# A change to a kernel

A Trainium2 kernel in raw Bass. Each change is traced through the code before it is run; then its result is given, and at the end why.

## The inputs

From the reference program:

~~~python
kernel_name = 'mk_gnn_resnorm_d4_gnn_r32_1eed57'
~~~

The reference program's inputs, by name, type and shape:

~~~text
x: float32 [50000, 128]
src: int32 [100000]
dst: int32 [100000]
L0_gnn_W1: float32 [128, 256]
L0_gnn_b1: float32 [256]
L0_gnn_W2: float32 [256, 128]
L0_gnn_b2: float32 [128]
L1_gnn_ws0: float32 [128, 256]
L1_gnn_wn0: float32 [128, 256]
L1_gnn_b0: float32 [256]
L1_gnn_ws1: float32 [256, 256]
L1_gnn_wn1: float32 [256, 256]
L1_gnn_b1: float32 [256]
L1_gnn_ws2: float32 [256, 128]
L1_gnn_wn2: float32 [256, 128]
L1_gnn_b2: float32 [128]
L2_gnn_W_msg: float32 [128, 128]
L2_gnn_b_msg: float32 [128]
L2_gnn_W_att: float32 [256, 1]
L2_gnn_b_att: float32 [1]
L2_gnn_W_ih: float32 [384, 128]
L2_gnn_b_ih: float32 [384]
L2_gnn_W_hh: float32 [384, 128]
L2_gnn_b_hh: float32 [384]
L2_gnn_gamma: float32 [128]
L2_gnn_beta: float32 [128]
L3_gnn_W_neigh: float32 [128, 128]
L3_gnn_b_neigh: float32 [128]
L3_gnn_W_self: float32 [128, 128]
L3_gnn_b_self: float32 [128]
~~~

## The kernel

This version passes the check below. Parts that the changes do not touch are left out, as marked.

~~~python
import math
from contextlib import ExitStack
import concourse.bass as bass
from concourse import mybir
F32 = mybir.dt.float32
F32R = mybir.dt.float32r
BF16 = mybir.dt.bfloat16
I32 = mybir.dt.int32
U32 = mybir.dt.uint32
ALU = mybir.AluOpType
ACT = mybir.ActivationFunctionType
AX_X = mybir.AxisListType.X
P = 128
D = 128
HID = 256
NODES = 50000
EDGES = 100000
BLK = 4
# ... lines 19 to 42 left out
AHEAD = 11
# ... lines 44 to 49 left out
KEEP = 4
# ... lines 51 to 127 left out
def build_program(nc, x, src, dst, w1, b1, w2, b2, ws0, wn0, sb0, ws1, wn1, sb1, ws2, wn2, sb2,
# ... lines 129 to 139 left out
    t_h = dram("t_h", (2 * NPAD, HID))
# ... lines 141 to 150 left out
    sums_by_width = {w: dram(f"sums_{w}", (NPAD + 2 * P, w)) for w in (D, MW, HID)}
# ... lines 152 to 174 left out
    w1_s = sb("w1_s", [P, HID])
# ... lines 176 to 178 left out
    ws0_s = sb("ws0_s", [P, HID])
    wn0_s = sb("wn0_s", [P, HID])
    sb0_r = sb("sb0_r", [P, 2, HID])
    ws1_s = sb("ws1_s", [P, 2, HID])
    wn1_s = sb("wn1_s", [P, 2, HID])
    sb1_c = sb("sb1_c", [P, 2])
    wuv_s = sb("wuv_s", [P, 2, HID])
# ... lines 186 to 199 left out
    bank = [top.enter_context(nc.psum_tensor(f"bank{i}", [P, 512], F32)) for i in range(8)]
# ... lines 201 to 211 left out
        def sem(self, name):
            self.own_sems.append(nc.alloc_semaphore(f"{self.name}_{name}"))
            return self.own_sems[-1]
        def sems(self, name, n=2):
            return [self.sem(f"{name}{u}") for u in range(n)]
    def weight_loads():
# ... lines 218 to 221 left out
        loads = [
# ... lines 223 to 226 left out
            (wuv_s[:, :, 0:D], ws2.rearrange("(k p) f -> p k f", p=P)),
            (wuv_s[:, :, D:HID], wn2.rearrange("(k p) f -> p k f", p=P)),
# ... lines 229 to 238 left out
        for k in range(2):
            loads += [(sb0_r[:, k, :], row(sb0, HID)), (bm_r[:, k, 0:D], row(b_msg, D)),
                      (bm_r[:, k, D:D + 1], row(b_att, 1))]
        return loads
    def sort_and_scale():
        with ExitStack() as ctx:
# ... lines 245 to 278 left out
            xin = [tmp(f"x{u}", [P, GRP]) for u in range(AHEAD)]
            made, padded, got, weighted = sem("made"), sem("padded"), sem("got"), sem("weights")
            chain, cast, marked = sem("chain"), sem("cast"), sem("marked")
            turned, kept, zeroed = sem("turned"), sem("kept"), sem("zeroed")
# ... lines 283 to 319 left out
            def _(sp):
                def load_rows(t):
                    if t == T - 1:
                        sp.dma_start(xin[t % AHEAD][0:LASTP, :],
                                     x[(T - 1) * GRP:NODES, :].rearrange("(p b) f -> p (b f)", b=BLK))\
                          .then_inc(loaded[t % AHEAD], 16)
                    else:
                        sp.dma_start(xin[t % AHEAD][:, :], group_of(x[0:(T - 1) * GRP, :], t))\
# ... lines 328 to 344 left out
                for t in range(T):
                    sp.wait_ge(scaled, t + 1)
                    sp.dma_start(group_of(t_x0[0:NPAD, :], t), xin[t % AHEAD][:, :])\
# ... lines 348 to 358 left out
            def _(pe):
                pe.wait_ge(made, MADE)
                for n in range(4):
                    pe.matmul(bank[4 + n][:, :], zeros[:, 0:P], zeros[:, :], start=True, stop=False,
                              skip_group_check=True)
# ... lines 364 to 371 left out
                pe.wait_ge(kept, 4)
                for n in range(2):
                    pe.matmul(bank[2 + n][:, :], zeros[:, 0:P], zeros[:, :], start=True, stop=False,
                              skip_group_check=True)
                pe.wait_ge(parted, 1)
                pe.matmul(bank[0][:, 0:COLS], ones[:, :], part[:, :], start=True, stop=True).then_inc(started, 1)
                def shift_piece(i):
                    pe.wait_ge(cummed, i + 1)
                    a, b = PIECES[i]
                    pe.matmul(bank[1][:, a:b], below[:, :], cum[:, a + 1:b + 1, BLK - 1], start=True, stop=False,
                              skip_group_check=True)
                    pe.matmul(bank[1][:, a:b], corner[:, :], cum[:, a:b, BLK - 1], start=False, stop=True,
                              skip_group_check=True).then_inc(shifted, 1)
                for n in range(ROUNDS):
# ... lines 386 to 388 left out
                    for c0 in range(n * PACK, min(n * PACK + PACK, EC)):
                        to, off = max(first_slot(c0), 0), first_slot(c0)
                        while to < min(off + OFFS, SLOTS):
                            upto = min(off + OFFS, SLOTS, (to // P + 1) * P)
                            last = pe.matmul(
# ... lines 394 to 397 left out
                                start=False, stop=False, skip_group_check=True)
                            to = upto
                        to, off = max(first_cell(c0), 0), first_cell(c0)
                        while to < min(off + CELLS, T * BLK):
                            upto = min(off + CELLS, T * BLK, (to // 256 + 1) * 256)
                            last = pe.matmul(
# ... lines 404 to 406 left out
                                start=False, stop=False, skip_group_check=True)
# ... lines 408 to 420 left out
            def _(act):
                act.wait_ge(turned, 1)
                act.activation(s_t[:, LEAD:LEAD + 512], bank[0][:, :], ACT.Copy).then_inc(kept, 1)
                act.activation(s_t[:, LEAD + 512:CW], bank[1][:, 0:CW - LEAD - 512], ACT.Copy).then_inc(kept, 1)
# ... lines 425 to 429 left out
                for t in range(T):
# ... lines 431 to 434 left out
                    for b in range(BLK):
                        f = slice(b * D, (b + 1) * D)
                        last = act.activation(xin[t % AHEAD][:, f], xin[t % AHEAD][:, f], ACT.Copy,
# ... lines 438 to 443 left out
            def _(dve):
# ... lines 445 to 483 left out
                dve.tensor_copy(d_t[:, LEAD:LEAD + 512], bank[2][:, :]).then_inc(kept, 1)
# ... lines 485 to 501 left out
                dve.tensor_tensor(above[:, :], d[:, :], bound[:, :], ALU.is_ge).then_inc(kept, 1)
                dve.wait_ge(kept, 4)
# ... lines 504 to 676 left out
    class EdgeRows:
        def __init__(self, ph, table, width, split=False):
# ... lines 679 to 723 left out
        def take_hi(self, act, q):
# ... lines 725 to 727 left out
            act.activation(self.hi[:, a:b, :], self.rows[:, a:b, :], ACT.Copy).then_inc(self.split, 1)
# ... lines 729 to 751 left out
        def sum_by_feature(self, pe, q, banks, close=True):
            todo = pieces(q.r, not (isinstance(q.t, int) and q.t >= T // SG * SG))
            for h, to in enumerate(banks):
                for i, (k, a, b, off) in enumerate(todo):
                    sources = ((self.hi, k), (self.lo, k)) if self.halves else ((self.rows, self.ring(q) + k),)
                    for s, (part, at) in enumerate(sources):
                        last = pe.matmul(to[:, a:b], part[:, at, h * P:(h + 1) * P],
                                         self.onehot[:, k, off:off + b - a], start=(i + s == 0),
                                         stop=(close and i + 1 == len(todo) and s + 1 == len(sources)),
                                         skip_group_check=True)
# ... lines 762 to 875 left out
    def kept_slab(kept, q):
        return kept[:, bass.ds(q.use(KEEP) * GRP, GRP)]
# ... lines 878 to 914 left out
    def general_sums(table, width, kind="rows"):
        JUNK = NPAD + P
        sums = sums_by_width[width]
        with ExitStack() as ctx:
# ... lines 919 to 936 left out
            parted, added, copied = ph.sem("parted"), ph.sem("added"), ph.sem("copied")
# ... lines 938 to 941 left out
            def _(sp):
# ... lines 943 to 958 left out
                sp.wait_ge(added, 16 * EC)
# ... lines 960 to 973 left out
            def _(pool):
# ... lines 975 to 984 left out
                with pool.Fori(0, EC) as c:
# ... lines 986 to 997 left out
                    pool.indirect_dma_start(
                        out=sums, out_offset=bass.IndirectOffsetOnAxis(ap=to_now[:, :], axis=0),
                        in_=part[:, :], in_offset=None, compute_op=ALU.add).then_inc(added, 16)
# ... lines 1001 to 1017 left out
            def _(dve):
# ... lines 1019 to 1027 left out
                with dve.Fori(0, EC) as c:
# ... lines 1029 to 1033 left out
                    dve.wait_ge(added, c * 16)
# ... lines 1035 to 1059 left out
    def scale_degrees():
        with ExitStack() as ctx:
# ... lines 1062 to 1067 left out
            turned, kept, link = ph.sem("turned"), ph.sem("kept"), ph.sem("link")
            block = ctx.enter_context(nc.Block())
            @block.sync
            def _(sp):
                sp.dma_start(deg[:, :], deg_d).then_inc(got, 16)
                sp.wait_ge(made, 2)
                sp.dma_start(dinv_d, root[:, :]).then_inc(kept, 16)
                sp.dma_start(inv_d, b[:, :]).then_inc(kept, 16)
                sp.wait_ge(kept, 32)
# ... lines 1077 to 1112 left out
    def scale_x():
        with ExitStack() as ctx:
            ph = Phase(ctx, "sx")
            xin, xout = ph.pair("in", [P, GRP], n=4), ph.pair("out", [P, GRP], n=4)
# ... lines 1117 to 1119 left out
            def _(sp):
                over_groups(sp, [(0, lambda q: load_x(sp, q, xin, loaded, scaled)),
# ... lines 1122 to 1125 left out
            def _(act):
                def scale(q):
# ... lines 1128 to 1130 left out
                    for b in range(BLK):
                        last = act.activation(xout[q.r][:, b * D:(b + 1) * D], xin[q.r][:, b * D:(b + 1) * D],
                                              ACT.Copy, scale=col(dinv_n, q.t * BLK + b))
# ... lines 1134 to 1143 left out
    def gcn_first():
        with ExitStack() as ctx:
            ph = Phase(ctx, "g1")
            e = EdgeRows(ph, t_x0, D, split=True)
            own_rows, xin = ph.pair("own", [P, GRP]), ph.pair("x", [P, GRP])
            scale_row = ph.pair("scale", [P, GRP])
            agg = ph.pair("agg", [P, GRP])
            hid = ph.pair("hid", [P, 2, GRP])
            hout, rout = ph.pair("hout", [P, GRP]), ph.pair("rout", [P, GRP])
# ... lines 1153 to 1161 left out
            def _(sp):
                over_groups(sp, [
                    (0, lambda q: load(sp, q, own_rows[q.u][:, :], own_group(t_x0, q.t), loaded[q.u], e.summed)),
                    (1, lambda q: load(sp, q, scale_row[q.u][:, :], row_of(dinv_d, q.t), loaded_s[q.u], agged)),
                    (6, lambda q: load_x(sp, q, xin, loaded_x, rested)),
                    (7, lambda q: store(sp, q, group_of(t_h0[0:NPAD, :], q.t), hout[q.u][:, :], scaled, st_h)),
                    (8, lambda q: store(sp, q, group_of(r1, q.t), rout[q.u][:, :], rested, st_r))])
                all_stored(sp, st_h, st_r)
            @block.tensor
            def _(pe):
                def sums(q):
# ... lines 1173 to 1177 left out
                    for b in range(BLK):
                        last = pe.matmul(nodes(bank[q.u])[:, b, :], own_rows[q.u][:, b * D:(b + 1) * D],
                                         id_own1[:, :], start=False, stop=(b == BLK - 1),
                                         skip_group_check=True)
# ... lines 1182 to 1190 left out
                def down(q):
# ... lines 1192 to 1194 left out
                    for b in range(BLK):
                        for h in range(2):
                            last = pe.matmul(bank[4 + q.u][:, b * D:(b + 1) * D],
                                             hid[q.u][:, h, b * P:(b + 1) * P], w2_s[:, h, :],
                                             start=(h == 0), stop=(h == 1), skip_group_check=True)
# ... lines 1200 to 1202 left out
            def _(act):
                def relu(q):
# ... lines 1205 to 1207 left out
                    for h in range(2):
                        last = act.activation(hid[q.u][:, h, :], bank[2 + 4 * q.u + h][:, :], ACT.Relu,
                                              bias=b1_c[:, h:h + 1])
                    last.then_inc(relued, 1)
                def scale(q):
# ... lines 1213 to 1216 left out
                    for b in range(BLK):
                        last = act.activation(hout[q.u][:, b * D:(b + 1) * D],
                                              bank[4 + q.u][:, b * D:(b + 1) * D], ACT.Copy,
# ... lines 1220 to 1223 left out
            def _(dve):
# ... lines 1225 to 1231 left out
                def rest(q):
# ... lines 1233 to 1236 left out
                    for b in range(BLK):
                        f = slice(b * D, (b + 1) * D)
                        last = dve.scalar_tensor_tensor(out=rout[q.u][:, f], in0=hout[q.u][:, f],
                                                        scalar=col(dinv2_n, q.t * BLK + b),
                                                        in1=xin[q.u][:, f], op0=ALU.mult, op1=ALU.add)
                    last.then_inc(link, 1)
                    dve.wait_ge(link, q.t + 1)
                    dve.tensor_tensor(rout[q.u][:, :], rout[q.u][:, :],
# ... lines 1245 to 1247 left out
    def gcn_second():
        with ExitStack() as ctx:
# ... lines 1250 to 1255 left out
            loaded, added, stored = ph.sems("loaded", 4), ph.sem("added"), ph.sems("stored", 4)
# ... lines 1257 to 1263 left out
            def _(sp):
                over_groups(sp, [
                    (3, lambda q: load(sp, q, rest[q.r][:, :], group_of(r1, q.t), loaded[q.r], added, 4)),
# ... lines 1267 to 1295 left out
            def _(act):
                def hold(q):
# ... lines 1298 to 1300 left out
                    act.activation(planes(agg[q.u]), nodes(bank[q.u]), ACT.Copy).then_inc(held, 1)
                def weight(q):
                    act.wait_ge(turned, q.t + 1)
                    if not is_first(q.t):
                        act.wait_ge(added, q.t - 1)
                    for b in range(BLK):
                        last = act.activation(scaled[q.u][:, b * D:(b + 1) * D],
                                              bank[2 + q.u][:, b * D:(b + 1) * D], ACT.Copy,
# ... lines 1309 to 1315 left out
                def catch(q):
# ... lines 1317 to 1319 left out
                    act.activation(xt[q.u][:, :], bank[4 + q.u][:, :], ACT.Copy).then_inc(caught, 1)
                over_groups(act, [(7, catch), (2, hold), (4, lambda q: ln.root(act, q)), (3, weight), (5, apply)])
            @block.vector
            def _(dve):
                def add(q):
# ... lines 1325 to 1328 left out
                    dve.tensor_tensor(z[q.r][:, :], scaled[q.u][:, :], rest[q.r][:, :], ALU.add)\
                       .then_inc(added, 1)
                    dve.wait_ge(added, q.t + 1)
                    ln.take_stats(dve, q, z[q.r])
                e.on_vector(dve, [(0, lambda q: e.prepare(dve, q)), (4, lambda q: ln.invert(dve, q)), (3, add)])
    def sage_first():
        with ExitStack() as ctx:
# ... lines 1336 to 1341 left out
            pre, hout = ph.pair("pre", [P, BLK * HID]), ph.pair("hout", [P, BLK * HID], n=4)
# ... lines 1343 to 1356 left out
                                        caught, st_t))])
                all_stored(sp, stored, st_t)
            @block.tensor
            def _(pe):
                def sums(q):
                    e.fetched(pe, q)
                    if not is_first(q.t):
                        pe.wait_ge(agged, q.t - 1)
                    e.sum_by_feature(pe, q, [bank[q.u]]).then_inc(e.summed, 1)
                def dense(q):
                    pe.wait_ge(agged, q.t + 1)
                    if not is_first(q.t):
                        pe.wait_ge(biased, q.t - 1)
                    for b in range(BLK):
                        to = bank[4 + 2 * q.u + b // 2][:, (b % 2) * HID:(b % 2 + 1) * HID]
                        pe.matmul(to, xt[q.r][:, b * P:(b + 1) * P], ws0_s[:, :], start=True, stop=False,
                                  skip_group_check=True)
                        last = pe.matmul(to, agg[q.u][:, b * P:(b + 1) * P], wn0_s[:, :], start=False,
                                         stop=True, skip_group_check=True)
                    last.then_inc(hidden, 1)
                def cross(q):
                    pe.wait_ge(relued, q.t + 1)
                    if not (isinstance(q.t, int) and q.t < 1):
                        pe.wait_ge(caught, q.t)
                    for h in range(2):
                        for b in range(BLK):
                            last = pe.transpose(bank[2 + h][:, b * P:(b + 1) * P],
                                                hout[q.r][:, b * HID + h * P:b * HID + (h + 1) * P], ident[:, :])
                    last.then_inc(crossed, 1)
                over_groups(pe, [(1, sums), (3, dense), (6, cross)])
            @block.scalar
            def _(act):
                def relu(q):
                    act.wait_ge(biased, q.t + 1)
                    if not is_first(q.t, 4):
                        act.wait_ge(stored[q.r], q.m * 16)
                        act.wait_ge(crossed, q.t - 3)
                    act.activation(hout[q.r][:, :], pre[q.u][:, :], ACT.Relu).then_inc(relued, 1)
                def catch(q):
                    act.wait_ge(crossed, q.t + 1)
                    if not is_first(q.t):
                        act.wait_ge(st_t[q.u], q.n * 16)
                    for h in range(2):
                        last = act.activation(ht[q.u][:, h, :], bank[2 + h][:, :], ACT.Copy)
                    last.then_inc(caught, 1)
                over_groups(act, [(7, catch), (5, relu), (0, lambda q: e.take_hi(act, q))])
            @block.vector
            def _(dve):
                def mean(q):
                    dve.wait_ge(loaded[q.r], q.m * 16 + 16)
                    dve.wait_ge(e.summed, q.t + 1)
                    if not is_first(q.t):
                        dve.wait_ge(hidden, q.t - 1)
                    dve.scalar_tensor_tensor(out=planes(agg[q.u]), in0=planes(xt[q.r]), scalar=own[:, 0:1],
                                             in1=nodes(bank[q.u]), op0=ALU.mult, op1=ALU.add)\
                       .then_inc(link, 1)
                    dve.wait_ge(link, q.t + 1)
                    dve.wait_ge(loaded_s[q.u], q.n * 16 + 16)
                    dve.tensor_tensor(agg[q.u][:, :], agg[q.u][:, :], scale_row[q.u][:, :], ALU.mult)\
                       .then_inc(agged, 1)
                def bias(q):
                    dve.wait_ge(hidden, q.t + 1)
                    if not is_first(q.t):
                        dve.wait_ge(relued, q.t - 1)
                    for i in range(2):
                        last = dve.tensor_tensor(pre[q.u][:, i * 512:(i + 1) * 512], bank[4 + 2 * q.u + i][:, :],
                                                 sb0_r[:, :, :].rearrange("p b f -> p (b f)"), ALU.add)
                    last.then_inc(biased, 1)
                e.on_vector(dve, [(2, mean), (4, bias), (0, lambda q: e.prepare_split(dve, q))])
    def sage_second():
        with ExitStack() as ctx:
            ph = Phase(ctx, "s2")
            e = EdgeRows(ph, t_h, HID, split=True)
            scale_row = ph.pair("scale", [P, GRP])
            xin = ph.pair("x", [P, GRP])
            ht, agg = ph.pair("ht", [P, 2, GRP], n=4), ph.pair("agg", [P, 2, GRP])
            hid = ph.pair("hid", [P, 2, GRP])
            vout, rout = ph.pair("vout", [P, GRP]), ph.pair("rout", [P, GRP])
            loaded, loaded_s, loaded_x = ph.sems("loaded", 4), ph.sems("loaded_s"), ph.sems("loaded_x")
            agged, link, link2 = ph.sem("agged"), ph.sem("link"), ph.sem("link2")
            hidden, relued, lowered = ph.sem("hidden"), ph.sem("relued"), ph.sem("lowered")
# ... lines 1438 to 1443 stand in the diff
            @block.sync
            def _(sp):
                def loads(q):
                    load(sp, q, ht[q.r][:, :, :].rearrange("p h g -> p (h g)"), slab_of(htt, q.t), loaded[q.r],
                         hidden, 4)
                    load(sp, q, scale_row[q.u][:, :], row_of(inv_d, q.t), loaded_s[q.u], agged)
                over_groups(sp, [
                    (0, loads),
                    (2, lambda q: load(sp, q, xin[q.u][:, :], own_group(t_x1, q.t), loaded_x[q.u],
                                       rested)),
                    (3, lambda q: store(sp, q, group_of(t_v[0:NPAD, :], q.t), vout[q.u][:, :], kept, st_v)),
                    (3, lambda q: store(sp, q, group_of(r2, q.t), rout[q.u][:, :], rested, st_r))])
                all_stored(sp, st_v, st_r)
            @block.tensor
            def _(pe):
                def sums(q):
                    e.fetched(pe, q)
                    if not is_first(q.t):
                        pe.wait_ge(agged, q.t - 1)
                    e.sum_by_feature(pe, q, [bank[2 * q.u], bank[2 * q.u + 1]]).then_inc(e.summed, 1)
                def across(q):
                    pe.wait_ge(agged, q.t + 1)
                    if not (isinstance(q.t, int) and q.t < 1):
                        pe.wait_ge(relued, q.t)
                    for o in range(2):
                        for k, (w, r) in enumerate(((ws1_s, ht[q.r]), (wn1_s, agg[q.u]))):
                            for h in range(2):
                                last = pe.matmul(bank[4 + o][:, :], w[:, h, o * P:(o + 1) * P], r[:, h, :],
                                                 start=(k + h == 0), stop=(k + h == 2))
                    last.then_inc(hidden, 1)
                def down(q):
                    pe.wait_ge(relued, q.t + 1)
# ... lines 1476 to 1488 stand in the diff
            def _(act):
                def relu(q):
                    act.wait_ge(hidden, q.t + 1)
                    if not is_first(q.t):
                        act.wait_ge(lowered, q.t - 1)
                    for h in range(2):
                        last = act.activation(hid[q.u][:, h, :], bank[4 + h][:, :], ACT.Relu,
                                              bias=sb1_c[:, h:h + 1])
                    last.then_inc(relued, 1)
                def keep(q):
                    act.wait_ge(lowered, q.t + 1)
# ... lines 1500 to 1506 stand in the diff
                def mean(q):
                    dve.wait_ge(loaded[q.r], q.m * 16 + 16)
                    dve.wait_ge(e.summed, q.t + 1)
                    if not is_first(q.t):
                        dve.wait_ge(hidden, q.t - 1)
                    for h in range(2):
                        last = dve.scalar_tensor_tensor(out=planes(agg[q.u][:, h, :]), in0=planes(ht[q.r][:, h, :]),
                                                        scalar=own[:, 0:1], in1=nodes(bank[2 * q.u + h]),
                                                        op0=ALU.mult, op1=ALU.add)
                    last.then_inc(link, 1)
                    dve.wait_ge(link, q.t + 1)
                    dve.wait_ge(loaded_s[q.u], q.n * 16 + 16)
                    for h in range(2):
                        last = dve.tensor_tensor(agg[q.u][:, h, :], agg[q.u][:, h, :], scale_row[q.u][:, :],
                                                 ALU.mult)
                    last.then_inc(agged, 1)
                def rest(q):
                    dve.wait_ge(lowered, q.t + 1)
# ... lines 1525 to 1531 stand in the diff
                                      sb2_r[:, :, :].rearrange("p b f -> p (b f)"), ALU.add)\
                       .then_inc(link2, 1)
                    dve.wait_ge(link2, q.t + 1)
                    dve.wait_ge(kept, q.t + 1)
                    for b in range(BLK):
                        f = slice(b * D, (b + 1) * D)
                        last = dve.scalar_tensor_tensor(out=rout[q.u][:, f], in0=vout[q.u][:, f],
                                                        scalar=col(selfinv_n, q.t * BLK + b),
                                                        in1=rout[q.u][:, f], op0=ALU.mult, op1=ALU.add)
                    last.then_inc(rested, 1)
                e.on_vector(dve, [(0, lambda q: e.prepare_split(dve, q)), (1, mean), (3, rest)])
    def sage_third():
        with ExitStack() as ctx:
            ph = Phase(ctx, "s3")
            e = EdgeRows(ph, t_v, D)
            ln = LayerNorm(ph)
            rest, z, x2 = ph.pair("rest", [P, GRP]), ph.pair("z", [P, GRP], n=4), ph.pair("x2", [P, GRP])
            xt, mout = ph.pair("xt", [P, GRP]), ph.pair("mout", [P, BLK * MW])
            loaded, added, turned = ph.sems("loaded"), ph.sem("added"), ph.sem("turned")
            held, timed, biased = ph.sem("held"), ph.sem("timed"), ph.sem("biased")
            st_x, st_m = ph.sems("stored_x"), ph.sems("stored_m")
            scaled, weighted = ph.pair("scaled", [P, GRP]), ph.sem("weighted")
            agg, caught, flipped = ph.pair("agg", [P, GRP]), ph.sem("caught"), ph.sem("flipped")
            asks, st_a = ph.pair("asks", [P, BLK]), ph.sems("stored_a")
            hx, st_h, noted, hidden = ph.pair("hx", [P, GRP]), ph.sems("stored_h"), ph.sem("noted"), ph.sem("hidden")
            block = ctx.enter_context(nc.Block())
            @block.gpsimd
            def _(pool):
                e.fetch(pool)
            @block.sync
            def _(sp):
                over_groups(sp, [
                    (4, lambda q: load(sp, q, rest[q.u][:, :], group_of(r2, q.t), loaded[q.u], added)),
                    (11, lambda q: store(sp, q, slab_of(x2t, q.t), xt[q.u][:, :], held, st_x)),
                    (13, lambda q: store(sp, q, slab_of(hxt, q.t), hx[q.u][:, :], noted, st_h)),
                    (13, lambda q: store(sp, q, group_of(t_m[0:NPAD, :], q.t), mout[q.u][:, :], biased, st_m)),
                    (13, lambda q: store(sp, q, asks_d[bass.ds(q.t, 1), :].rearrange("o (p b) -> (o p) b", b=BLK),
                                         asks[q.u][:, :], biased, st_a))])
                all_stored(sp, st_x, st_m, st_a, st_h)
            @block.tensor
            def _(pe):
                def sums(q):
                    e.fetched(pe, q)
                    if not is_first(q.t):
                        pe.wait_ge(caught, q.t - 1)
                    e.sum_by_feature(pe, q, [bank[q.u]]).then_inc(e.summed, 1)
                def flip(q):
                    pe.wait_ge(caught, q.t + 1)
                    if not is_first(q.t):
                        pe.wait_ge(weighted, q.t - 1)
                    for b in range(BLK):
                        last = pe.transpose(bank[2 + q.u][:, b * P:(b + 1) * P],
                                            agg[q.u][:, b * P:(b + 1) * P], ident[:, :])
                    last.then_inc(flipped, 1)
                def turn(q):
                    pe.wait_ge(ln.applied, q.t + 1)
                    if not (isinstance(q.t, int) and q.t < 1):
                        pe.wait_ge(held, q.t)
                    for b in range(BLK):
                        last = pe.transpose(bank[4][:, b * P:(b + 1) * P],
                                            x2[q.u][:, b * D:(b + 1) * D], ident[:, :])
                    last.then_inc(turned, 1)
                def message(q):
                    pe.wait_ge(held, q.t + 1)
                    if not (isinstance(q.t, int) and q.t < 1):
                        pe.wait_ge(noted, q.t)
                    pe.matmul(bank[5][:, :], whh_s[:, 2 * P:3 * P], xt[q.u][:, :], start=True, stop=True)\
                      .then_inc(hidden, 1)
                    if not (isinstance(q.t, int) and q.t < 1):
                        pe.wait_ge(biased, q.t)
                    for b in range(BLK):
                        last = pe.matmul(bank[6 + b // 2][:, (b % 2) * MW:(b % 2 + 1) * MW],
                                         xt[q.u][:, b * P:(b + 1) * P], wm_s[:, :], start=True, stop=True,
                                         skip_group_check=True)
                    last.then_inc(timed, 1)
                over_groups(pe, [(3, flip), (1, sums), (11, message), (9, turn)])
            @block.scalar
            def _(act):
                def catch(q):
                    act.wait_ge(e.summed, q.t + 1)
                    if not is_first(q.t):
                        act.wait_ge(flipped, q.t - 1)
                    act.activation(planes(agg[q.u]), nodes(bank[q.u]), ACT.Copy).then_inc(caught, 1)
                def weight(q):
                    act.wait_ge(flipped, q.t + 1)
                    if not is_first(q.t):
                        act.wait_ge(added, q.t - 1)
                    for b in range(BLK):
                        last = act.activation(scaled[q.u][:, b * D:(b + 1) * D],
                                              bank[2 + q.u][:, b * D:(b + 1) * D], ACT.Copy,
# ... lines 1622 to 1627 left out
                def hold(q):
# ... lines 1629 to 1632 left out
                    act.activation(xt[q.u][:, :], bank[4][:, :], ACT.Copy).then_inc(held, 1)
                def note(q):
# ... lines 1635 to 1637 left out
                    act.activation(hx[q.u][:, :], bank[5][:, :], ACT.Copy).then_inc(noted, 1)
# ... lines 1639 to 1641 left out
            def _(dve):
                def add(q):
# ... lines 1644 to 1647 left out
                    dve.tensor_tensor(z[q.r][:, :], scaled[q.u][:, :], rest[q.u][:, :], ALU.add)\
                       .then_inc(added, 1)
                    dve.wait_ge(added, q.t + 1)
# ... lines 1651 to 1665 left out
    def attend(kept):
        XS = 8
        with ExitStack() as ctx:
# ... lines 1669 to 1688 left out
            def new_h(q):
                return kept_slab(kept, q) if q.d % KEEP == 0 else hn[q.u][:, :]
# ... lines 1691 to 1716 left out
            def _(pe):
                def sums(q):
# ... lines 1719 to 1723 left out
                    for b in range(BLK):
                        last = pe.matmul(nodes(bank[q.u])[:, b, :], mine[q.u][:, b, :],
                                         id_own[:, :], start=False, stop=(b == BLK - 1),
                                         skip_group_check=True)
# ... lines 1728 to 1746 left out
            def _(act):
# ... lines 1748 to 1756 left out
                def weigh(q):
# ... lines 1758 to 1762 left out
                    for b in range(BLK):
                        last = act.activation(mine[q.u][:, b, :], own_rows[q.u][:, b * MW:b * MW + D],
                                              ACT.Copy, scale=att[q.u][:, b:b + 1])
                    last.then_inc(mailed, 1)
                def hold(q):
# ... lines 1768 to 1770 left out
                    act.activation(planes(agg[q.u]), nodes(bank[q.u]), ACT.Copy).then_inc(agged, 1)
# ... lines 1772 to 1853 left out
    def batch_normed(kept):
        XS = 8
        with ExitStack() as ctx:
            ph = Phase(ctx, "bn")
            ln = PairedLayerNorm(ph)
            hin, xin = ph.pair("h", [P, GRP], n=XS), ph.pair("x", [P, GRP], n=XS)
# ... lines 1860 to 1864 left out
            def _(sp):
                def loads(q):
# ... lines 1867 to 1869 left out
                    load(sp, q, xin[s][:, :], slab_of(x2t, q.t), loaded_x[s], turned, XS)
# ... lines 1871 to 1883 left out
            def _(pe):
                def join(q):
# ... lines 1886 to 1890 left out
                    for b in range(BLK):
                        f = slice(b * P, (b + 1) * P)
                        pe.matmul(bank[s][:, f], y[q.r][:, f], ident[:, :], start=True, stop=False,
                                  skip_group_check=True)
                        last = pe.matmul(bank[s][:, f], xin[s][:, f], ident[:, :], start=False, stop=True,
                                         skip_group_check=True)
# ... lines 1897 to 1899 left out
            def _(dve):
                def scale(q):
# ... lines 1902 to 1904 left out
                    h = hin[s][:, :] if s % KEEP else kept_slab(kept, q)
# ... lines 1906 to 1913 left out
    def combine():
        with ExitStack() as ctx:
# ... lines 1916 to 1920 left out
            loaded, held, dense_done, added = ph.sems("loaded"), ph.sem("held"), ph.sem("dense"), ph.sem("added")
# ... lines 1922 to 1941 left out
            def _(pe):
# ... lines 1943 to 1952 left out
                def dense(q):
                    pe.wait_ge(held, q.t + 1)
                    if not is_first(q.t):
                        pe.wait_ge(added, q.t - 1)
                    for b in range(BLK):
                        to = bank[4 + q.u][:, b * D:(b + 1) * D]
                        pe.matmul(to, agg[q.u][:, b * P:(b + 1) * P], wn_s[:, :], start=True, stop=False,
                                  skip_group_check=True)
                        last = pe.matmul(to, xt[q.u][:, b * P:(b + 1) * P], wsx_s[:, :], start=False,
                                         stop=True, skip_group_check=True)
# ... lines 1963 to 1965 left out
            def _(act):
                def hold(q):
# ... lines 1968 to 1970 left out
                    act.activation(planes(agg[q.u]), nodes(bank[q.u]), ACT.Copy)
                    act.activation(xt[q.u][:, :], bank[2 + q.u][:, :], ACT.Copy).then_inc(held, 1)
# ... lines 1973 to 1978 left out
            def _(dve):
                def add(q):
# ... lines 1981 to 1983 left out
                    dve.tensor_tensor(z[q.r][:, :], bank[4 + q.u][:, :],
                                      b3_r[:, :, :].rearrange("p b f -> p (b f)"), ALU.add)\
                       .then_inc(added, 1)
                    dve.wait_ge(added, q.t + 1)
# ... lines 1988 to 1994 left out
    with top:
# ... lines 1996 to 2005 left out
        if_general((general_sums, t_h, HID))
# ... lines 2007 to 2010 left out
        with nc.sbuf_tensor("kept", [P, -(-T // KEEP) * GRP], F32) as kept:
            attend(kept)
            batch_constants()
            batch_normed(kept)
# ... lines 2015 to 2039 left out
~~~

## The check

Each version is built for the chip and then run in the instruction-level simulator with its race detector on. The run must end, and the outputs must be finite and agree with the reference within bounds. A version can fail by a data race, a semaphore race, a deadlock, NaN or inf, wrong values, a read of memory that it has not written, or a refusal by the build. The simulator fills memory that was never written with NaN and refuses most reads of bytes that still belong to an earlier tile.

## Change 1, to the kernel above

~~~diff
--- before.py
+++ after.py
@@ -1438,6 +1438,10 @@
             kept, added, rested = ph.sem("kept"), ph.sem("added"), ph.sem("rested")
             st_v, st_r = ph.sems("stored_v"), ph.sems("stored_r")
             block = ctx.enter_context(nc.Block())
+            def half_of(tile, i):
+                return tile[:, :].rearrange("p (b f) -> p b f", b=BLK)[:, 2 * i:2 * i + 2, :]
+            def lowered_half(i, w):
+                return bank[6 + i][:, :].rearrange("p (b f) -> p b f", f=HID)[:, :, w * D:(w + 1) * D]
             @block.gpsimd
             def _(pool):
                 e.fetch(pool)
@@ -1476,13 +1480,11 @@
                     if not (isinstance(q.t, int) and q.t < 1):
                         pe.wait_ge(kept, q.t)
                         pe.wait_ge(added, q.t)
-                    for w in range(2):
-                        for b in range(BLK):
-                            for h in range(2):
-                                last = pe.matmul(bank[6 + w][:, b * D:(b + 1) * D],
-                                                 hid[q.u][:, h, b * P:(b + 1) * P],
-                                                 wuv_s[:, h, w * D:(w + 1) * D],
-                                                 start=(h == 0), stop=(h == 1), skip_group_check=True)
+                    for b in range(BLK):
+                        for h in range(2):
+                            last = pe.matmul(bank[6 + b // 2][:, (b % 2) * HID:(b % 2 + 1) * HID],
+                                             hid[q.u][:, h, b * P:(b + 1) * P], wuv_s[:, h, :],
+                                             start=(h == 0), stop=(h == 1), skip_group_check=True)
                     last.then_inc(lowered, 1)
                 over_groups(pe, [(1, sums), (2, across), (3, down)])
             @block.scalar
@@ -1500,7 +1502,9 @@
                     if not is_first(q.t):
                         act.wait_ge(st_v[q.u], q.n * 16)
                         act.wait_ge(rested, q.t - 1)
-                    act.activation(vout[q.u][:, :], bank[7][:, :], ACT.Copy).then_inc(kept, 1)
+                    for i in range(2):
+                        last = act.activation(half_of(vout[q.u], i), lowered_half(i, 1), ACT.Copy)
+                    last.then_inc(kept, 1)
                 over_groups(act, [(0, lambda q: e.take_hi(act, q)), (2, relu), (3, keep)])
             @block.vector
             def _(dve):
@@ -1525,8 +1529,10 @@
                     dve.wait_ge(loaded_x[q.u], q.n * 16 + 16)
                     if not is_first(q.t):
                         dve.wait_ge(st_r[q.u], q.n * 16)
-                    dve.tensor_tensor(rout[q.u][:, :], bank[6][:, :], xin[q.u][:, :], ALU.add)\
-                       .then_inc(added, 1)
+                    for i in range(2):
+                        last = dve.tensor_tensor(half_of(rout[q.u], i), lowered_half(i, 0), half_of(xin[q.u], i),
+                                                 ALU.add)
+                    last.then_inc(added, 1)
                     dve.wait_ge(added, q.t + 1)
                     dve.tensor_tensor(rout[q.u][:, :], rout[q.u][:, :],
                                       sb2_r[:, :, :].rearrange("p b f -> p (b f)"), ALU.add)\
~~~

### Trace

1. The diff, hunk by hunk, all in `sage_second`.
- Hunk 1 adds two views. `half_of(tile, i)` is blocks 2i, 2i+1 of a [P, 512] SBUF tile, shape [P, 2, 128]. `lowered_half(i, w)` is `bank[6 + i]` seen as [P, 2, 256], columns w·128 to (w+1)·128.
- Hunk 2, `down` on TensorE: 16 matmuls of 128 columns into `bank[6 + w]` become 8 matmuls of 256 columns into `bank[6 + b // 2]`, with moving operand `wuv_s[:, h, :]`. `lowered` is still incremented on the last one.
- Hunk 3, `keep` on ScalarE: one copy from `bank[7]` becomes two, from `lowered_half(0, 1)` and `lowered_half(1, 1)`, into `vout[q.u]`. `kept` goes on the second.
- Hunk 4, `rest` on VectorE: one add from `bank[6]` becomes two, from `lowered_half(0, 0)` and `lowered_half(1, 0)`, into `rout[q.u]`. `added` goes on the second.

2. Shapes. `bank` has [P, 512] fp32 tiles, and `scale_x` slices group tiles by `b * D` for b up to 3, so GRP is 512. `half_of` gives f = 512/4 = 128 and two blocks. `lowered_half` gives b = 512/256 = 2 and a 128-wide slice. Both views are [128, 2, 128], dim 0 is the partition, and the later steps (128 and 256 elements) stay inside the row. The shapes agree.

3. Matmul placement, run by hand. b=0 writes bank 6, columns 0:256; b=1 bank 6, 256:512; b=2 bank 7, 0:256; b=3 bank 7, 256:512. Each output is 256 fp32, 1 KiB, inside one 2 KiB bank. The stationary operand `hid[q.u][:, h, b * P:(b + 1) * P]` is 128×128, and the moving operand `wuv_s[:, h, :]` is 128×256. Who writes all 256 columns of `wuv_s`? The loads `wuv_s[:, :, 0:D]` from `ws2` and `wuv_s[:, :, D:HID]` from `wn2` do, and the old code read both halves already. The operands are legal and written.

4. Can `start=(h == 0)` of b=1 spoil b=0 in the same bank? The Trainium skill, "PSUM — Partial Sum Buffer", states that a first matmul clears the written-bits of the whole bank but not the data, and that matmuls start and complete in program order. The order is b=0 h=0 (start), b=0 h=1 (adds), b=1 h=0 (start), b=1 h=1 (adds). The group of b=0 is finished before b=1 clears the bits, and no later matmul adds onto columns 0:256. Bank 7 follows the same pattern with b=2 and b=3, so the sums are intact.

5. Values. In the old code `bank[6]` held w=0 (`ws2`) and went to `rout`; `bank[7]` held w=1 (`wn2`) and went to `vout`. Now block b holds the `ws2` result in its first 128 columns and the `wn2` result in its second 128. `lowered_half(0, 1)` is bank 6, columns 128:256 and 384:512, the `wn2` part of blocks 0 and 1, and goes to `vout` columns 0:256. `lowered_half(1, 1)` is the same columns of bank 7, blocks 2 and 3, into `vout` 256:512. `lowered_half(i, 0)` is columns 0:128 and 256:384, the `ws2` part, added to the matching half of `xin`. Each add has one PSUM input and one SBUF input, which is legal. The mapping reproduces the old result.

6. Write against read on banks 6 and 7. `keep` starts with `act.wait_ge(lowered, q.t + 1)` and `rest` with `dve.wait_ge(lowered, q.t + 1)`. `lowered` fires on the matmul b=3 h=1, the last of eight in order. For reuse, `down` waits `kept >= q.t` and `added >= q.t`: at t=0 nothing, at t=1 both at 1, at a middle trip such as t=40 both at 40, at the last trip both at T−1. Each count still rises by one per group, on the second instruction of each pair, and the ScalarE and VectorE queues are strict FIFO. No wait was removed, so TensorE is kept apart from both readers.

7. Neighbours on each engine. The two copies write disjoint halves of `vout[q.u]`, after `st_v[q.u] >= q.n * 16` and `rested >= q.t - 1`. The two adds write disjoint halves of `rout[q.u]`, after `st_r[q.u] >= q.n * 16`. The bias add over all of `rout[q.u]` follows `dve.wait_ge(added, q.t + 1)`, which is incremented on the second add only. The same shape, an increment on the last of two and then a wait, orders `mean` through `link`; the increment is attached to the later instruction of an in-order queue. No fault is found here.

8. Reader against reader. In the old code ScalarE read only bank 7 and VectorE only bank 6, so the two could overlap freely. Now ScalarE reads bank 6 and then bank 7, and VectorE reads bank 6 and then bank 7, each on all 128 partitions. Does any wait separate them?
- Before its copies, `keep` waits on `lowered >= t+1`, `st_v[q.u]` and `rested >= t−1`. The last concerns group t−2. It does not wait on `added`.
- Before its adds, `rest` waits on `lowered >= t+1`, `loaded_x[q.u]` and `st_r[q.u]`. Its `dve.wait_ge(kept, q.t + 1)` stands after `link2`, that is after both bank reads.
- The bodies of `keep` and of this part of `rest` are printed in full between the listing and the diff, so no hidden wait lies there.

9. Trips. At t=0, `lowered` reaches 1; `keep` has no other wait, and `rest` needs only `loaded_x[0] >= 16`. Both then read bank 6 at once, ScalarE columns 128:256 and 384:512, VectorE columns 0:128 and 256:384. At t=1 `lowered` reaches 2 and the same holds. At t=40, `rested >= 39` is met by group 38 and orders nothing of group 40. Could the other stages order them indirectly? `relu` waits on `hidden`, which follows `agged` from `mean`, and in the VectorE list `mean` stands before `rest`, so that chain covers `mean` and earlier groups and not this group's adds. The last trip is no different. The pair is unordered in every group.

10. Is a read beside a read at different columns a conflict? The Trainium skill, "PSUM — Partial Sum Buffer", states that any two different engines on one bank and quadrant raise a collision error, a ScalarE read with a VectorE read included, whether they touch the same bytes or disjoint columns, and that colliding readers mostly get wrong data. Its rule is to guard by bank and quadrant and not by address. Both engines span all four quadrants of banks 6 and 7, so the conflict applies.

11. Deadlock and space. All semaphore counts per group are unchanged and no wait was added, so no cycle appears. No tensor was allocated.

12. Weighing. Shapes, accumulation flags, values and the TensorE guards all close. One fault remains: from group 0 onward the ScalarE copy of `lowered_half(0, 1)` and the VectorE add from `lowered_half(0, 0)` access bank 6, and then bank 7, released by the same `lowered` value with nothing between them. The missing order holds on every schedule. The remaining doubt is whether the check counts a read-read pair on disjoint columns. The forecast is a PSUM bank conflict reported as a data race in `sage_second`.

Verdict before the run: it fails with a data race (chance of passing: 12 in 100).

### Result

The version failed with a data race.

~~~text
PsumBankConflict: PSUM bank conflict (core 0): DVE READ(bank6) and the earlier Activation READ(bank6) both use PSUM bank 6, partitions 0-31, and nothing orders them: the earlier instruction is Activation instruction #2567 and engine DVE is only synchronized with Activation instructions through #2564.
Prior Instruction I-15677 : ACT Activation wait:S[s2_lowered]>=1 out=[dt.float32@s2_vout0_set:[[512, 128], [1, 256]]] in=[dt.float32@bank6_set+128:[[512, 128], [256, 2], [1, 128]], 0, 1, 0] func=ActivationFunctionType.Copy 
Current Instruction I-15999 : DVE TensorTensor wait:S[s2_loaded_x0]>=16 out=[dt.float32@s2_rout0_set:[[512, 128], [1, 256]]] in=[dt.float32@bank6_set:[[512, 128], [256, 2], [1, 128]], dt.float32@s2_x0_set:[[512, 128], [1, 256]]] op=AluOpType.add 
~~~

## Trying a fix

Steps 8 to 10 found it: DVE's `lowered_half(0, 0)` read and Activation #2567's `bank6_set+128` read meet in bank 6, synchronized only through #2564. This repair is to order both readers in banks 6 and 7; moving `rest`'s existing `kept` wait before its adds adds no semaphore.

~~~diff
--- before.py
+++ after.py
@@ -1530,4 +1530,5 @@
                     if not is_first(q.t):
                         dve.wait_ge(st_r[q.u], q.n * 16)
+                    dve.wait_ge(kept, q.t + 1)
                     for i in range(2):
                         last = dve.tensor_tensor(half_of(rout[q.u], i), lowered_half(i, 0), half_of(xin[q.u], i),
@@ -1539,5 +1540,4 @@
                        .then_inc(link2, 1)
                     dve.wait_ge(link2, q.t + 1)
-                    dve.wait_ge(kept, q.t + 1)
                     for b in range(BLK):
                         f = slice(b * D, (b + 1) * D)
~~~

Both VectorE adds now start after the second ScalarE copy of their group. The next group's copies need `lowered`, whose matmuls wait on `added`, so the reverse order holds too. The earlier wait could risk a cycle, but `keep` needs only `rested >= q.t - 1` and this group's `lowered`, neither of which needs this group's adds. Counts and space stay the same. A hidden second fault is the small remaining doubt. Chance of passing: 94 in 100.

The patched version passed the check.

The run confirms that the patched version passes the check; it was not run on a chip. The patch cures the fault but orders more than needed: VectorE's bank 6 add also waits for ScalarE's bank 7 copy, so the two engines' bank reads no longer overlap within a group. The repacked matmuls stay. The forecast's "needs only" is false: `keep` also waits for `st_v[q.u]` at `q.n * 16`, from an earlier store.

## Why change 1 failed

The deciding rule is in the Trainium skill, "PSUM — Partial Sum Buffer": two engines on one bank and quadrant collide, read against read and disjoint columns included. Before the change `keep` read only `bank[7]` and `rest` only `bank[6]`, which kept them apart. By that page a chip raises a collision error and can return wrong data when the reads overlap (not run).

The trace in hindsight. Step 8 decided it by listing both readers' banks and waits, and step 10 supplied the rule. The result settles the doubt of step 12: the check counts a read beside a read on disjoint columns. Step 9's test for an indirect order rested on `over_groups` and `e.on_vector`, whose lines are left out; the message confirms the missing order for group 0 only. The bank 7 pair is not reported; the patched version orders it too, through `kept`.

To carry over. When a change repacks matmul outputs so that one PSUM bank holds data for both ScalarE and VectorE, list each reader's banks and 32-partition quadrants before and after, and look for an order, made by semaphores, between the two reads wherever they share a bank and a quadrant. Disjoint columns and a common wait on the producer do not separate them.
